# A change to a kernel

A Trainium2 kernel in Tile for eight cores. Each change is traced through the code before it is run; then its result is given, and at the end why.

## The inputs

From the reference program:

~~~python
kernel_name = 'mk_vit_tower_d1_tok_img1024_r4_df9e49'
~~~

The reference program's inputs, by name, type and shape, before any split over the cores:

~~~text
x: bfloat16 [64, 3, 224, 224]
L0_tok_W: bfloat16 [256, 768]
L0_tok_b: bfloat16 [256]
L0_attn_log_A: bfloat16 [256]
L0_attn_W_B: bfloat16 [256, 256]
L0_attn_b_B: bfloat16 [256]
L0_attn_W_C: bfloat16 [256, 256]
L0_attn_b_C: bfloat16 [256]
L0_attn_W_D: bfloat16 [256, 256]
L0_attn_b_D: bfloat16 [256]
L0_attn_log_dt: bfloat16 [1]
L0_ffn_in_proj_w: bfloat16 [768, 256]
L0_ffn_in_proj_b: bfloat16 [768]
L0_ffn_out_proj_w: bfloat16 [256, 256]
L0_ffn_out_proj_b: bfloat16 [256]
L0_ffn_ln1_g: bfloat16 [256]
L0_ffn_ln1_b: bfloat16 [256]
L0_ffn_ln2_g: bfloat16 [256]
L0_ffn_ln2_b: bfloat16 [256]
L0_ffn_wg: bfloat16 [256, 8]
L0_ffn_w1: bfloat16 [8, 256, 1024]
L0_ffn_b1: bfloat16 [8, 1024]
L0_ffn_w2: bfloat16 [8, 1024, 256]
L0_ffn_b2: bfloat16 [8, 256]
~~~

## The kernel

This version passes the check below.

~~~python
import numpy as np
import concourse.bass as bass
import concourse.tile as tile
from concourse import mybir
from concourse.kernels.custom_comms.mesh import (
    tile_mesh_allgather_device,
    tile_mesh_alltoall_device,
)
F32, F16, BF = mybir.dt.float32, mybir.dt.float16, mybir.dt.bfloat16
AF, ALU, AX = mybir.ActivationFunctionType, mybir.AluOpType, mybir.AxisListType
G8 = [list(range(8))]
CAP, NT, NC, NP, NQ = 1568, 196, 26, 13, 208
EPS = 1e-5
GROUPS = [(0, 2), (2, 5), (5, 9), (9, 13)]
def input_shard_spec():
    ax = ("core_a", "core_b", "hbm")
    return {
        "x": (ax, None, None, None),
        "L0_ffn_w1": (ax, None, None),
        "L0_ffn_b1": (ax, None),
        "L0_ffn_w2": (ax, None, None),
        "L0_ffn_b2": (ax, None),
    }
def _consts():
    k = np.arange(128)[:, None]
    m = np.arange(128)[None, :]
    ident = k == m
    row = (k % 64) == (m % 64)
    first = row & (k < 64) & (m >= 64)
    tri = (k < 64) & (k < m % 64)
    dup = (k < 64) & (k == m % 64)
    blk = (k // 64) == (m // 64)
    e01 = (k < 2) & (m >= 0)
    f16 = np.concatenate([ident, row, first, tri, dup, blk, e01, e01, e01, e01], 1).astype(np.float16)
    tab = np.zeros((8, 32), np.float32)
    for c in range(8):
        tab[c, 0:13] = [1.0 if 26 * c + 2 * t < NT else 0.0 for t in range(13)]
        tab[c, 16:24] = [1.0 if cc < c else 0.0 for cc in range(8)]
    return f16, tab
def kernel(tc, ins, outs):
    nc = tc.nc
    V, S, P, T, Q = nc.vector, nc.scalar, nc.gpsimd, nc.tensor, nc.sync
    ins = {k: v[:] for k, v in ins.items()}
    out = outs[0][:]
    big_np, tab_np = _consts()
    big_d = nc.inline_tensor(big_np, name="cst_big")
    tab_d = nc.inline_tensor(tab_np, name="cst_tab")
    hsnd = nc.dram_tensor("hsnd", [8, 8, NC, 256], BF)
    hrcv = nc.dram_tensor("hrcv", [8, 8, NC, 256], BF)
    gdr = nc.dram_tensor("gdr", [4, 32, 128], F16)
    pid = nc.sync.partition_id()
    with tc.sbuf_pool(name="const", bufs=1) as cp:
        A = tc.tile_pool(name="pa", bufs=1)
        ap_ = A.__enter__()
        big = cp.tile([128, 1280], F16, name="big")
        S.dma_start(out=big[:, 0:128], in_=big_d[:, 0:128])
        x = ins["x"]
        xt = []
        for t in range(3):
            n = 3 if t < 2 else 2
            X = ap_.tile([126, 3584], BF, name=f"X{t}")
            xsrc = x[3 * t:3 * t + n].rearrange("i c (gh pr) w -> (i c gh) (pr w)", pr=16)
            for h in range(2):
                Q.dma_start(out=X[0:n * 42, h * 1792:(h + 1) * 1792], in_=xsrc[:, h * 1792:(h + 1) * 1792])
            xt.append(X)
            if t == 0:
                Wsb = ap_.tile([128, 2, 768], BF, name="Wsb")
                S.dma_start(out=Wsb[:], in_=ins["L0_tok_W"].rearrange("(h p) k -> p h k", p=128))
                S.dma_start(out=big[:, 128:1280], in_=big_d[:, 128:1280])
        ident = big[:, 0:128]
        mrow = big[:, 128:256]
        mfirst = big[:, 256:384]
        mtri = big[:, 384:512]
        mdup = big[:, 512:640]
        mblk = big[:, 640:768]
        e01 = big[:, 768:1280]
        def load_rows(name, key, rows, pool=cp):
            t = pool.tile([128, rows // 128, ins[key].shape[-1]], BF, name=name)
            Q.dma_start(out=t[:], in_=ins[key].rearrange("(h p) k -> p h k", p=128))
            return t
        br = cp.tile([128, 3, 256], BF, name="br")
        P.memset(br[:], 0.0)
        def brow(slot, r, key):
            S.dma_start(out=br[r:r + 1, slot, :], in_=ins[key].unsqueeze(0))
        def col(name, key, n, eng):
            t = cp.tile([128, n // 128], BF, name=name)
            src = ins[key]
            src = src if src.ndim == 1 else src[0]
            eng.dma_start(out=t[:], in_=src.rearrange("(h p) -> p h", p=128))
            return t
        def bcast(name, key, n):
            t = cp.tile([128, n], BF, name=name)
            S.dma_start(out=t[:], in_=ins[key].unsqueeze(0).partition_broadcast(128))
            return t
        brow(0, 0, "L0_tok_b")
        brow(1, 0, "L0_attn_b_B")
        brow(2, 0, "L0_attn_b_C")
        brow(2, 1, "L0_attn_b_D")
        ldt = bcast("ldt", "L0_attn_log_dt", 1)
        WB = load_rows("WB", "L0_attn_W_B", 256, ap_)
        WC = load_rows("WC", "L0_attn_W_C", 256, ap_)
        WD = load_rows("WD", "L0_attn_W_D", 256, ap_)
        lAc = col("lAc", "L0_attn_log_A", 256, S)
        b2b = bcast("b2b", "L0_ffn_ln2_b", 256)
        w1 = ap_.tile([128, 2, 1024], BF, name="w1")
        Q.dma_start(out=w1[:], in_=ins["L0_ffn_w1"][0].rearrange("(h p) k -> p h k", p=128))
        w2 = ap_.tile([128, 8, 256], BF, name="w2")
        Q.dma_start(out=w2[:], in_=ins["L0_ffn_w2"][0].rearrange("(h p) k -> p h k", p=128))
        WI = load_rows("WI", "L0_ffn_in_proj_w", 768, ap_)
        WO = load_rows("WO", "L0_ffn_out_proj_w", 256, ap_)
        WG = load_rows("WG", "L0_ffn_wg", 256)
        g1b = bcast("g1b", "L0_ffn_ln1_g", 256)
        b1b = bcast("b1b", "L0_ffn_ln1_b", 256)
        g2b = bcast("g2b", "L0_ffn_ln2_g", 256)
        g1c = col("g1c", "L0_ffn_ln1_g", 256, Q)
        b1nc = col("b1nc", "L0_ffn_ln1_b", 256, Q)
        inb = col("inb", "L0_ffn_in_proj_b", 768, Q)
        eb1 = col("eb1", "L0_ffn_b1", 1024, Q)
        eb2 = col("eb2", "L0_ffn_b2", 256, Q)
        bO = col("bO", "L0_ffn_out_proj_b", 256, Q)
        tab = cp.tile([128, 32], F32, name="tab")
        Q.dma_start(out=tab[:], in_=tab_d[bass.ds(pid, 1), :].partition_broadcast(128))
        identb = cp.tile([128, 128], BF, name="identb")
        V.tensor_copy(out=identb[:], in_=ident)
        nidentb = cp.tile([128, 128], BF, name="nidentb")
        V.tensor_scalar(nidentb[:], ident, -1.0, None, op0=ALU.mult)
        mh = cp.tile([128, 4], F32, name="mh")
        V.memset(mh[:], -0.5)
        def ln_scalars(pool, mv, n, w, tag, std=None):
            r = pool.tile([128, 3, 4], F32, tag=tag, name=tag)
            V.tensor_scalar(r[:n, 2, 0:w], mv[:, :, 1], EPS, None, op0=ALU.add)
            P.tensor_tensor(out=r[:n, 0, 0:w], in0=r[:n, 2, 0:w], in1=mh[:n, 0:w], op=ALU.pow)
            V.scalar_tensor_tensor(r[:n, 1, 0:w], mv[:, :, 0], -1.0, r[:n, 0, 0:w], op0=ALU.mult, op1=ALU.mult)
            if std is not None:
                V.tensor_tensor(out=std, in0=r[:n, 2, 0:w], in1=r[:n, 0, 0:w], op=ALU.mult)
            return r
        Vb = cp.tile([128, NC, 2, 128], F16, name="Vb")
        P.memset(Vb[:], 0.0)
        oh = cp.tile([128, 16, 8], F16, name="oh")
        pref = cp.tile([128, 8], F32, name="pref")
        for e in range(8):
            P.memset(pref[:, e:e + 1], float(8 - e))
        gmp = []
        for g in range(4):
            gt = cp.tile([128, 16, 8], F16, name=f"gmp{g}")
            P.memset(gt[:], 0.0)
            gmp.append(gt)
        zr = cp.tile([128, 64, 2, NC], F16, name="zr")
        hh = cp.tile([128, NP, 256], BF, name="hh")
        W12 = cp.tile([128, 8, 514], F16, name="W12")
        WIT = cp.tile([128, 2, 768], BF, name="WIT")
        WOT = cp.tile([128, 2, 256], BF, name="WOT")
        wgs = cp.tile([128, 2, 8], F16, name="wgs")
        wgb = cp.tile([128, 8], F32, name="wgb")
        obr = cp.tile([128, 2], F32, name="obr")
        B12 = cp.tile([128, 4, 256], F16, name="B12")
        inb32 = cp.tile([128, 6], F32, name="inb32")
        g1c32 = cp.tile([128, 2], F32, name="g1c32")
        with tc.psum_pool(name="psa", bufs=3) as ps, tc.tile_pool(name="wk", bufs=3) as wp:
            def tp(dt=BF):
                return ps.tile([128, 1024], dt, tag="tp", name="tp")
            def mm():
                return ps.tile([128, 512], F32, tag="mm", name="mm", bufs=5)
            WT = ap_.tile([128, 3, 2, 256], BF, name="WT")
            XT = ap_.tile([128, 2, 4768], BF, name="XT")
            V.memset(XT[:, :, 4704:4768], 0.0)
            for q, js in ((0, (0, 1)), (1, (2,))):
                t = tp()
                for a, j in enumerate(js):
                    for h in range(2):
                        for e in range(2):
                            o = ((a * 2 + h) * 2 + e) * 128
                            T.transpose(t[:, o:o + 128], Wsb[:, e, j * 256 + h * 128:j * 256 + h * 128 + 128], identb[:])
                S.copy(out=WT[:, js[0]:js[-1] + 1].rearrange("p j h e -> p (j h e)"), in_=t[:, 0:len(js) * 512])
            def patches(t):
                n = 126 if t < 2 else 84
                XR = ap_.tile([126, 2, 14, 128], BF, name=f"XR{t}")
                for h in range(2):
                    V.tensor_copy(out=XR[:n, h].rearrange("p g (r c) -> p g r c", r=8),
                                  in_=xt[t][:n, h * 1792:(h + 1) * 1792].rearrange("p (r g c) -> p g r c", r=8, g=14))
                for h in range(2):
                    for b in range(2):
                        pt = tp()
                        for w in range(7):
                            T.transpose(pt[:, w * n:(w + 1) * n], XR[:n, h, b * 7 + w, :], identb[:n, :n])
                        dst = XT[:, h, t * 1764:t * 1764 + n * 14].rearrange("p (a g) -> p a g", g=14)[:, :, b * 7:b * 7 + 7]
                        S.copy(out=dst, in_=pt[:, 0:7 * n].rearrange("p (g a) -> p a g", g=7))
            def transposed(dst, src, ro, scale=None):
                for k in range(2):
                    pt = tp()
                    for r in range(ro):
                        T.transpose(pt[:, r * 128:(r + 1) * 128], src[:, r, k * 128:(k + 1) * 128], identb[:])
                    if scale is not None:
                        V.tensor_scalar(dst[:, k, :], pt[:, :ro * 128], scale, None, op0=ALU.mult)
                    else:
                        S.copy(out=dst[:, k, :], in_=pt[:, :ro * 128])
            WBT = ap_.tile([128, 2, 256], BF, name="WBT")
            WDT = ap_.tile([128, 2, 256], BF, name="WDT")
            WCT = ap_.tile([128, 2, 256], F16, name="WCT")
            coef = ap_.tile([128, 2, 2 * NQ], F32, name="coef")
            dt = cp.tile([128, 1], F32, name="dt")
            Ab = cp.tile([128, 2], F32, name="Ab")
            def ssm_weights():
                S.activation(out=dt[:], in_=ldt[:], func=AF.Exp)
                S.activation(out=Ab[:], in_=lAc[:], func=AF.Exp)
                V.tensor_scalar(Ab[:], Ab[:], dt[:], None, op0=ALU.mult)
                S.activation(out=Ab[:], in_=Ab[:], func=AF.Exp, scale=-1.0)
                P.memset(coef[:], 0.0)
                for h in range(2):
                    for i in range(2):
                        c = coef[:, h, i * NQ + 1:(i + 1) * NQ]
                        V.tensor_scalar(c, c, Ab[:, h:h + 1], None, op0=ALU.add)
                transposed(WBT, WB, 2)
                transposed(WDT, WD, 2)
                transposed(WCT, WC, 2, dt[:])
            u = ap_.tile([104, 8, 2, 256], F16, name="u")
            st1 = ap_.tile([104, 8, 2, 2], F32, name="st1")
            std1 = ap_.tile([104, 8, 2], F32, name="std1")
            dstd = ap_.tile([104, 8, 2, 104], F16, name="dstd")
            uT = ap_.tile([128, 2, 8, NQ], F16, name="uT")
            xs = ap_.tile([128, 2, 8, NQ], F16, name="xs")
            zsend = ap_.tile([128, 8, 8, 2, NC], F16, name="zsend")
            hs = ap_.tile([104, 8, 2, 256], BF, name="hs")
            def stats(dst_mv, src, n):
                b6 = wp.tile([128, 6], F32, tag="b6", name="b6", bufs=4)
                V.bn_stats(out=b6[:n, :], in_=src)
                V.bn_aggr(out=dst_mv, in_=b6[:n, :])
            def embed(img):
                m = mm()
                for hf in range(2):
                    o = m[:104, hf * 256:(hf + 1) * 256]
                    T.matmul(o, lhsT=e01[:, 0:104], rhs=br[:, 0, :], start=True, stop=False)
                    for k in range(6):
                        j, h = k % 3, k // 3
                        c0 = img * 588 + hf * 312 + j
                        T.matmul(o, lhsT=XT[:, h, c0:c0 + 310:3], rhs=WT[:, j, h, :], start=False, stop=(k == 5))
                for hf in range(2):
                    o = m[:104, hf * 256:(hf + 1) * 256]
                    stats(st1[:, img, hf, :], o, 104)
                r = ln_scalars(wp, st1[:, img], 104, 2, "ra", std1[:, img, :])
                for hf in range(2):
                    S.activation(out=u[:, img, hf, :], in_=m[:104, hf * 256:(hf + 1) * 256], func=AF.Identity, scale=r[:104, 0, hf:hf + 1], bias=r[:104, 1, hf:hf + 1])
                for hf in range(2):
                    P.tensor_scalar(dstd[:, img, hf, :], ident[:104, :104], std1[:, img, hf:hf + 1], None, op0=ALU.mult)
                t = tp(F16)
                for k in range(2):
                    for hf in range(2):
                        T.transpose(t[:, k * NQ + hf * 104:k * NQ + hf * 104 + 104], u[:, img, hf, k * 128:(k + 1) * 128], ident[:104, :104])
                V.tensor_copy(out=uT[:, :, img, :], in_=t[:, 0:2 * NQ].rearrange("p (k n) -> p k n", k=2))
            def scan(b):
                for h in range(2):
                    m = mm()
                    T.matmul(m[:, 0:2 * NQ], lhsT=br[:, 1, h * 128:(h + 1) * 128], rhs=e01[:, 0:2 * NQ], start=True, stop=False)
                    for k in range(2):
                        T.matmul(m[:, 0:2 * NQ], lhsT=WBT[:, k, h * 128:(h + 1) * 128], rhs=uT[:, k, 2 * b:2 * b + 2, :].rearrange("p a n -> p (a n)"), start=False, stop=(k == 1))
                    V.tensor_tensor_scan(out=xs[:, h, 2 * b:2 * b + 2, :].rearrange("p a n -> p (a n)"), data0=coef[:, h, :], data1=m[:, 0:2 * NQ], initial=0.0, op0=ALU.mult, op1=ALU.add)
            def ssm_out(img):
                m = mm()
                mv = wp.tile([104, 2, 2], F32, tag="mv", name="mv")
                for hf in range(2):
                    o = m[:104, hf * 256:(hf + 1) * 256]
                    n0 = hf * 104
                    T.matmul(o, lhsT=e01[:, 0:104], rhs=br[:, 2, :], start=True, stop=False)
                    T.matmul(o, lhsT=dstd[:, img, hf, :], rhs=u[:, img, hf, :], start=False, stop=False)
                    for k in range(2):
                        T.matmul(o, lhsT=uT[:, k, img, n0:n0 + 104], rhs=WDT[:, k, :], start=False, stop=False)
                    for k in range(2):
                        T.matmul(o, lhsT=xs[:, k, img, n0:n0 + 104], rhs=WCT[:, k, :], start=False, stop=(k == 1))
                for hf in range(2):
                    stats(mv[:, hf, :], m[:104, hf * 256:(hf + 1) * 256], 104)
                r = ln_scalars(wp, mv[:], 104, 2, "ra")
                zs = wp.tile([104, 2, 256], F16, tag="zs", name="zs")
                for hf in range(2):
                    S.activation(out=zs[:, hf, :], in_=m[:104, hf * 256:(hf + 1) * 256], func=AF.Identity, scale=r[:104, 0, hf:hf + 1], bias=r[:104, 1, hf:hf + 1])
                tt = tp(F16)
                for k in range(2):
                    for hf in range(2):
                        T.transpose(tt[:, k * NQ + hf * 104:k * NQ + hf * 104 + 104], zs[:, hf, k * 128:(k + 1) * 128], ident[:104, :104])
                V.tensor_copy(out=zsend[:, :, img].rearrange("p c k n -> p k c n"), in_=tt[:, 0:2 * NQ].rearrange("p (k c n) -> p k c n", k=2, c=8))
                for hf in range(2):
                    S.activation(out=hs[:, img, hf, :], in_=m[:104, hf * 256:(hf + 1) * 256], func=AF.Identity, bias=st1[:, img, hf, 0:1])
                    Q.dma_start(out=hsnd[4 * hf:4 * hf + 4, img], in_=hs[:, img, hf, :])
            def merged():
                V.tensor_copy(out=inb32[:], in_=inb[:])
                V.tensor_copy(out=g1c32[:], in_=g1c[:])
                w1T = ap_.tile([128, 8, 256], BF, name="w1T")
                for q in range(2):
                    t = tp()
                    for k in range(2):
                        for f in range(4):
                            T.transpose(t[:, f * 256 + k * 128:f * 256 + k * 128 + 128], w1[:, k, (q * 4 + f) * 128:(q * 4 + f + 1) * 128], identb[:])
                    S.copy(out=w1T[:, q * 4:q * 4 + 4, :].rearrange("p f d -> p (f d)"), in_=t[:])
                w12m = ap_.tile([128, 514], F16, name="w12m")
                for k in range(2):
                    m = mm()
                    for f in range(8):
                        T.matmul(m[:, 0:256], lhsT=w1T[:, f, k * 128:(k + 1) * 128], rhs=w2[:, f, :], start=(f == 0), stop=(f == 7))
                    V.tensor_scalar(w12m[:, k * 256:(k + 1) * 256], m[:, 0:256], g1c32[:, k:k + 1], None, op0=ALU.mult)
                hb = mm()
                for f in range(8):
                    for k in range(2):
                        T.matmul(hb[:, f:f + 1], lhsT=w1[:, k, f * 128:(f + 1) * 128], rhs=b1nc[:, k:k + 1], start=(k == 0), stop=(k == 1))
                hbT = ap_.tile([128, 8], BF, name="hbT")
                V.tensor_tensor(out=hbT[:], in0=hb[:, 0:8], in1=eb1[:], op=ALU.add)
                for d in range(2):
                    for f in range(8):
                        T.matmul(hb[:, 16 + d:17 + d], lhsT=w2[:, f, d * 128:(d + 1) * 128], rhs=hbT[:, f:f + 1], start=(f == 0), stop=(f == 7))
                V.tensor_tensor(out=w12m[:, 512:514], in0=hb[:, 16:18], in1=eb2[:], op=ALU.add)
                tile_mesh_allgather_device(tc, W12[:], w12m[:], "R p f -> S p R f", replica_groups=G8)
            def attention_weights():
                transposed(WIT, WI, 6)
                transposed(WOT, WO, 2)
                m = mm()
                for f in range(2):
                    for k in range(2):
                        T.matmul(m[:, f:f + 1], lhsT=WOT[:, k, f * 128:(f + 1) * 128], rhs=inb[:, 4 + k:5 + k], start=(k == 0), stop=(k == 1))
                V.tensor_tensor(out=obr[:], in0=m[:, 0:2], in1=bO[:], op=ALU.add)
                for k in range(2):
                    V.tensor_scalar(wgs[:, k, :], WG[:, k, :], g1c32[:, k:k + 1], None, op0=ALU.mult)
                m = mm()
                for k in range(2):
                    T.matmul(m[:, 0:8], lhsT=b1nc[:, k:k + 1].to_broadcast([128, 128]), rhs=WG[:, k, :], start=(k == 0), stop=(k == 1))
                V.tensor_copy(out=wgb[:], in_=m[:, 0:8])
            patches(0)
            for n in range(12):
                if n % 3 == 1 and n < 6:
                    patches(n // 3 + 1)
                if n < 8:
                    embed(n)
                if n == 0:
                    ssm_weights()
                if n % 2 == 0 and 2 <= n < 10:
                    scan(n // 2 - 1)
                if n >= 4:
                    ssm_out(n - 4)
                if n == 5:
                    merged()
                if n == 7:
                    attention_weights()
            tile_mesh_alltoall_device(tc, zr[:].rearrange("p (r l) k n -> p r (l k n)", r=8), zsend[:].rearrange("p c l k n -> p c (l k n)"), replica_groups=G8)
            b12t = ap_.tile([128, 2, 4, 128], F16, name="b12t")
            P.memset(b12t[:], 0.0)
            for d in range(2):
                for t in range(4):
                    P.tensor_copy(out=b12t[:, d, t, t * 8:t * 8 + 8], in_=W12[:, :, 512 + d])
            bt = tp(F16)
            for t in range(4):
                for d in range(2):
                    T.transpose(bt[:, t * 256 + d * 128:t * 256 + d * 128 + 128], b12t[:, d, t, :], ident)
            S.copy(out=B12[:].rearrange("p t d -> p (t d)"), in_=bt[:])
            hin, hout = hsnd[:].rearrange("s l n d -> s (l n d)"), hrcv[:].rearrange("s l n d -> s (l n d)")
            tile_mesh_alltoall_device(tc, hout, hin, "R S F -> S R F", replica_groups=G8)
            for n2 in range(2):
                Q.dma_start(out=hh[n2 * 64:n2 * 64 + 64], in_=hrcv[:].rearrange("r l (t two) d -> two (r l) t d", two=2)[n2])
        A.__exit__(None, None, None)
        with tc.tile_pool(name="pc", bufs=1) as cc, tc.tile_pool(name="wc", bufs=2) as wc, tc.psum_pool(name="psc", bufs=2) as ps:
            def tp16():
                return ps.tile([128, 1024], F16, tag="tp", name="tp16")
            def mm():
                return ps.tile([128, 512], F32, tag="mm", name="mm", bufs=4)
            zl = cc.tile([128, 2, NC, 64], F16, name="zl")
            QT = cc.tile([128, 2, NP * 128], F16, name="QT")
            KT = cc.tile([128, 2, NP * 128], F16, name="KT")
            z1T = cc.tile([128, NP, 2, 128], F16, name="z1T")
            y1 = cc.tile([128, NP, 256], F16, name="y1")
            moe = cc.tile([128, NP, 256], F16, name="moe")
            def inputs(g):
                a, b = GROUPS[g]
                np_ = b - a
                W = np_ * 128
                cols = slice(a * 128, b * 128)
                zv = zr[:].rearrange("p l k n -> p k n l")
                for dst, f0, eng in ((QT, 0, 0), (KT, 2, 1)):
                    for f in range(2):
                        m = mm()
                        for k in range(2):
                            T.matmul(m[:, 0:W], lhsT=WIT[:, k, (f0 + f) * 128:(f0 + f + 1) * 128], rhs=zv[:, k, 2 * a:2 * b], start=(k == 0), stop=(k == 1))
                        if eng == 0:
                            S.activation(out=dst[:, f, cols], in_=m[:, 0:W], func=AF.Identity, bias=inb32[:, f0 + f:f0 + f + 1])
                        else:
                            V.tensor_scalar(dst[:, f, cols], m[:, 0:W], inb32[:, f0 + f:f0 + f + 1], None, op0=ALU.add)
                for n0 in range(2 * a, 2 * b, 4):
                    nn = min(4, 2 * b - n0)
                    m = mm()
                    for n in range(nn):
                        for h2 in range(2):
                            for k in range(2):
                                T.matmul(m[h2 * 64:h2 * 64 + 64, n * 128:(n + 1) * 128], lhsT=zr[:, :, k, n0 + n],
                                         rhs=WIT[:, k, 512:768].rearrange("p (a h d) -> p h a d", a=2, h=2)[:, h2], start=(k == 0), stop=(k == 1))
                    for h2 in range(2):
                        pr = slice(h2 * 64, h2 * 64 + 64)
                        (S.copy if h2 else V.tensor_copy)(out=Vb[pr, n0:n0 + nn, :, h2 * 64:h2 * 64 + 64], in_=m[pr, 0:nn * 128].rearrange("p (n a d) -> p n a d", n=nn, a=2))
            def scores(g):
                a, b = GROUPS[g]
                np_ = b - a
                W = np_ * 128
                sc = ps.tile([128, 2, 512], F32, tag="sc", name="sc", bufs=1)
                for t in range(np_):
                    for n2 in range(2):
                        c0 = (a + t) * 128 + n2 * 64
                        for hp in range(2):
                            for h2 in range(2):
                                pr = slice(h2 * 64, h2 * 64 + 64)
                                T.matmul(sc[n2 * 64:n2 * 64 + 64, h2, (t * 2 + hp) * 64:(t * 2 + hp) * 64 + 64], lhsT=QT[pr, hp, c0:c0 + 64], rhs=KT[pr, hp, c0:c0 + 64], start=True, stop=True)
                mx = wc.tile([128, 2, 8], F32, tag="mx", name="mx")
                sv = sc[:, :, 0:W].rearrange("p h (a m) -> p h a m", m=64)
                V.tensor_reduce(out=mx[:, :, 0:2 * np_], in_=sv, axis=AX.X, op=ALU.max)
                sub = wc.tile([128, 2, 512], F32, tag="sub", name="sub")
                V.tensor_tensor(out=sub[:, :, 0:W].rearrange("p h (a m) -> p h a m", m=64), in0=sv, in1=mx[:, :, 0:2 * np_].unsqueeze(3).to_broadcast([128, 2, 2 * np_, 64]), op=ALU.subtract)
                ex = wc.tile([128, 8, 2, 64], F16, tag="ex", name="ex")
                S.activation(out=ex[:, 0:2 * np_].rearrange("p a h m -> p h a m"), in_=sub[:, :, 0:W].rearrange("p h (a m) -> p h a m", m=64), func=AF.Exp, scale=0.125)
                sm = wc.tile([128, 8, 2], F32, tag="sm", name="sm")
                V.tensor_reduce(out=sm[:, 0:2 * np_], in_=ex[:, 0:2 * np_], axis=AX.X, op=ALU.add)
                V.reciprocal(out=sm[:, 0:2 * np_], in_=sm[:, 0:2 * np_])
                P.tensor_tensor(out=ex[:, 0:2 * np_], in0=ex[:, 0:2 * np_], in1=sm[:, 0:2 * np_].unsqueeze(3).to_broadcast([128, 2 * np_, 2, 64]), op=ALU.mult)
                return ex
            def values(g, ex):
                a, b = GROUPS[g]
                np_ = b - a
                W = np_ * 128
                pt = tp16()
                for q in range(2 * np_):
                    T.transpose(pt[:, q * 128:q * 128 + 128], ex[:, q].rearrange("p h m -> p (h m)"), ident)
                PT = wc.tile([128, 4, 2, 128], F16, tag="PT", name="PT")
                V.tensor_copy(out=PT[:, 0:np_].rearrange("p t a l -> p (t a l)"), in_=pt[:, 0:np_ * 256])
                OT = wc.tile([128, 2, 512], F16, tag="OT", name="OT")
                for hp in range(2):
                    ot = mm()
                    for t in range(np_):
                        for n2 in range(2):
                            T.matmul(ot[:, t * 128 + n2 * 64:t * 128 + n2 * 64 + 64], lhsT=Vb[:, 2 * (a + t) + n2, hp, :], rhs=PT[:, t, hp, n2 * 64:n2 * 64 + 64], start=True, stop=True)
                    S.copy(out=OT[:, hp, 0:W], in_=ot[:, 0:W])
                return OT
            def project(g, OT):
                a, b = GROUPS[g]
                np_ = b - a
                zv = zr[:].rearrange("p l k n -> p k n l")
                for k in range(2):
                    S.activation(out=zl[:, k, 2 * a:2 * b, :], in_=zv[:, k, 2 * a:2 * b], func=AF.Identity, bias=obr[:, k:k + 1])
                for t0 in range(0, np_, 2):
                    tn = min(2, np_ - t0)
                    ao = mm()
                    mv = wc.tile([128, 2, 2], F32, tag="mv", name="mvc")
                    for t in range(t0, t0 + tn):
                        o = ao[:, (t - t0) * 256:(t - t0) * 256 + 256]
                        for k in range(2):
                            T.matmul(o[:, k * 128:(k + 1) * 128], lhsT=zl[:, k, 2 * (a + t):2 * (a + t) + 2, :].rearrange("p n l -> p (n l)"), rhs=ident, start=(k == 0), stop=False)
                        for k in range(2):
                            T.matmul(o, lhsT=OT[:, k, t * 128:(t + 1) * 128], rhs=WOT[:, k, :], start=False, stop=(k == 1))
                    for t in range(t0, t0 + tn):
                        o = ao[:, (t - t0) * 256:(t - t0) * 256 + 256]
                        b6 = wc.tile([128, 6], F32, tag="b6", name="b6c", bufs=4)
                        V.bn_stats(out=b6[:], in_=o)
                        V.bn_aggr(out=mv[:, t - t0, :], in_=b6[:])
                    r = ln_scalars(wc, mv[:, 0:tn], 128, tn, "rc")
                    pz = tp16()
                    for t in range(t0, t0 + tn):
                        z1 = wc.tile([128, 256], F16, tag="z1", name="z1", bufs=6)
                        S.activation(out=z1[:], in_=ao[:, (t - t0) * 256:(t - t0) * 256 + 256], func=AF.Identity, scale=r[:, 0, t - t0:t - t0 + 1], bias=r[:, 1, t - t0:t - t0 + 1])
                        for k in range(2):
                            T.transpose(pz[:, (t - t0) * 256 + k * 128:(t - t0) * 256 + k * 128 + 128], z1[:, k * 128:(k + 1) * 128], ident)
                        P.tensor_tensor(out=y1[:, a + t, :], in0=z1[:], in1=g1b[:], op=ALU.mult)
                        P.tensor_tensor(out=y1[:, a + t, :], in0=y1[:, a + t, :], in1=b1b[:], op=ALU.add)
                    V.tensor_copy(out=z1T[:, a + t0:a + t0 + tn].rearrange("p t k n -> p (t k n)"), in_=pz[:, 0:tn * 256])
            def gating(g):
                a, b = GROUPS[g]
                np_ = b - a
                m = mm()
                for t in range(np_):
                    for k in range(2):
                        T.matmul(m[:, t * 8:t * 8 + 8], lhsT=z1T[:, a + t, k, :], rhs=wgs[:, k, :], start=(k == 0), stop=(k == 1))
                lgs = wc.tile([128, 4, 8], F32, tag="lgs", name="lgs")[:, 0:np_]
                V.tensor_tensor(out=lgs, in0=m[:, 0:np_ * 8].rearrange("p (t e) -> p t e", e=8), in1=wgb[:].unsqueeze(1).to_broadcast([128, np_, 8]), op=ALU.add)
                gm = wc.tile([128, 4], F32, tag="gm", name="gm")[:, 0:np_]
                gmb = gm.unsqueeze(2).to_broadcast([128, np_, 8])
                V.tensor_reduce(out=gm, in_=lgs, axis=AX.X, op=ALU.max)
                V.tensor_tensor(out=lgs, in0=lgs, in1=gmb, op=ALU.subtract)
                eq = wc.tile([128, 4, 8], F32, tag="eq", name="eq")[:, 0:np_]
                V.scalar_tensor_tensor(eq, lgs, 0.0, pref[:].unsqueeze(1).to_broadcast([128, np_, 8]), op0=ALU.is_ge, op1=ALU.mult)
                S.activation(out=lgs, in_=lgs, func=AF.Exp)
                gate = wc.tile([128, 4], F32, tag="gate", name="gate")[:, 0:np_]
                V.tensor_reduce(out=gate, in_=lgs, axis=AX.X, op=ALU.add)
                V.reciprocal(out=gate, in_=gate)
                V.tensor_reduce(out=gm, in_=eq, axis=AX.X, op=ALU.max)
                V.tensor_tensor(out=eq, in0=eq, in1=gmb, op=ALU.is_equal)
                V.tensor_tensor(out=oh[:, a:b, :], in0=eq, in1=tab[:, a:b].unsqueeze(2).to_broadcast([128, np_, 8]), op=ALU.mult)
                V.tensor_tensor(out=gmp[g][:, 0:np_, :], in0=oh[:, a:b, :], in1=gate.unsqueeze(2).to_broadcast([128, np_, 8]), op=ALU.mult)
                gt = tp16()
                T.transpose(gt[:, 0:128], gmp[g][:].rearrange("p t e -> p (t e)"), ident)
                gT = wc.tile([128, 128], F16, tag="gT", name="gT")
                V.tensor_copy(out=gT[:], in_=gt[:, 0:128])
                Q.dma_start(out=gdr[g, 0:np_ * 8], in_=gT[0:np_ * 8, :])
                gb = wc.tile([128, 4, 8, 128], F16, tag="gb", name="gb")
                Q.dma_start(out=gb[:, 0:np_].rearrange("p t e n -> p (t e n)"), in_=gdr[g:g + 1, 0:np_ * 8].rearrange("o a n -> o (a n)").partition_broadcast(128))
                return gT, gb
            def experts(g, gT, gb):
                a, b = GROUPS[g]
                for t in range(b - a):
                    xg = wc.tile([128, 8, 2, 128], F16, tag="xg", name="xg", bufs=3)
                    V.tensor_tensor(out=xg[:].rearrange("p e k n -> p k e n"), in0=z1T[:, a + t].unsqueeze(2).to_broadcast([128, 2, 8, 128]),
                                      in1=gb[:, t].unsqueeze(1).to_broadcast([128, 2, 8, 128]), op=ALU.mult)
                    m = mm()
                    o = m[:, 0:256]
                    T.matmul(o, lhsT=gT[:], rhs=B12[:, t, :], start=True, stop=False)
                    for e in range(8):
                        for k in range(2):
                            T.matmul(o, lhsT=xg[:, e, k, :], rhs=W12[:, e, k * 256:(k + 1) * 256], start=False, stop=(e == 7 and k == 1))
                    S.copy(out=moe[:, a + t, :], in_=o)
                V.tensor_tensor(out=hh[:, a:b, :], in0=hh[:, a:b, :], in1=b2b[:].unsqueeze(1).to_broadcast([128, b - a, 256]), op=ALU.add)
            call = cc.tile([128, 8, 8], F16, name="call")
            def counts():
                m = mm()
                for t in range(NP):
                    T.matmul(m[:, 0:8], lhsT=mrow, rhs=oh[:, t, :], start=(t == 0), stop=(t == NP - 1))
                cnt = cc.tile([128, 8], F16, name="cnt")
                V.tensor_copy(out=cnt[:], in_=m[:, 0:8])
                tile_mesh_allgather_device(tc, call[:], cnt[:], "R p f -> S p R f", replica_groups=G8)
            def keeps():
                loc = mm()
                lv = loc[:, 0:104].rearrange("p (t e) -> p t e", e=8)
                T.matmul(loc[:, 0:104], lhsT=mfirst, rhs=oh[:, 0:NP].rearrange("p t e -> p (t e)"), start=True, stop=False)
                for t in range(NP - 1):
                    T.matmul(lv[:, t + 1:, :], lhsT=mrow, rhs=oh[:, t:t + 1, :].to_broadcast([128, NP - 1 - t, 8]), start=False, stop=False)
                ccm = cc.tile([128, 8, 8], F16, name="ccm")
                V.tensor_tensor(out=ccm[:], in0=call[:], in1=tab[:, 16:24].unsqueeze(2).to_broadcast([128, 8, 8]), op=ALU.mult)
                for c in range(8):
                    T.matmul(lv, lhsT=mtri, rhs=call[:, c:c + 1, :].to_broadcast([128, NP, 8]), start=False, stop=False)
                for c in range(8):
                    T.matmul(lv, lhsT=mdup, rhs=ccm[:, c:c + 1, :].to_broadcast([128, NP, 8]), start=False, stop=(c == 7))
                kq = cc.tile([128, NP, 8], F32, name="kq")
                V.scalar_tensor_tensor(kq[:], lv, float(CAP), oh[:, 0:NP], op0=ALU.is_lt, op1=ALU.mult)
                kp = cc.tile([128, NP], F32, name="kp")
                V.tensor_reduce(out=kp[:], in_=kq[:], axis=AX.X, op=ALU.add)
                return kp
            EX, O, G = {}, {}, {}
            inputs(0)
            inputs(1)
            EX[0] = scores(0)
            for n in range(1, 7):
                if n + 1 < 4:
                    inputs(n + 1)
                if n < 4:
                    EX[n] = scores(n)
                if 0 <= n - 1 < 4:
                    O[n - 1] = values(n - 1, EX[n - 1])
                    project(n - 1, O[n - 1])
                    G[n - 1] = gating(n - 1)
                    if n - 1 == 3:
                        counts()
                if 0 <= n - 3 < 4:
                    experts(n - 3, *G[n - 3])
            kp = keeps()
            every = cc.tile([128, 8, NP, 256], BF, name="every")
            ob = cc.tile([128, NP, 256], BF, name="ob")
            ov = out.rearrange("l (m two) d -> two l m d", two=2)
            for g, (a, b) in enumerate(GROUPS):
                np_ = b - a
                mv = wc.tile([128, 4, 2], F32, tag="mvd", name="mvd")
                vs = []
                for t in range(a, b):
                    v = wc.tile([128, 256], F32, tag="v", name="v", bufs=6)
                    V.scalar_tensor_tensor(v[:], moe[:, t, :], kp[:, t:t + 1], y1[:, t, :], op0=ALU.mult, op1=ALU.add)
                    b6 = wc.tile([128, 6], F32, tag="b6", name="b6d", bufs=4)
                    V.bn_stats(out=b6[:], in_=v[:])
                    V.bn_aggr(out=mv[:, t - a, :], in_=b6[:])
                    vs.append(v)
                r = ln_scalars(wc, mv[:, 0:np_], 128, np_, "rd")
                for t in range(a, b):
                    y = wc.tile([128, 256], BF, tag="y", name="y", bufs=4)
                    S.activation(out=y[:], in_=vs[t - a][:], func=AF.Identity, scale=r[:, 0, t - a:t - a + 1], bias=r[:, 1, t - a:t - a + 1])
                    V.tensor_tensor(out=y[:], in0=y[:], in1=g2b[:], op=ALU.mult)
                    V.tensor_tensor(out=ob[:, t, :], in0=y[:], in1=hh[:, t, :], op=ALU.add)
                tile_mesh_allgather_device(tc, every[:, :, a:b, :].rearrange("p c t d -> p c (t d)"), ob[:, a:b, :].rearrange("p t d -> p (t d)"), "R p f -> S p R f", replica_groups=G8)
                for c in range(8):
                    w = min(b, 7) if c == 7 else b
                    for n2 in range(2):
                        if w > a:
                            (Q if n2 else S).dma_start(out=ov[n2, :, c * NP + a:c * NP + w], in_=every[n2 * 64:n2 * 64 + 64, c, a:w, :])
~~~

## The check

Each version is built for the chip and then run in the instruction-level simulator with its race detector on. The run must end, and the outputs must be finite and agree with the reference within bounds. A version can fail by a data race, a semaphore race, a deadlock, NaN or inf, wrong values, a read of memory that it has not written, or a refusal by the build. The simulator fills memory that was never written with NaN and refuses most reads of bytes that still belong to an earlier tile. Tile gives a tile its slot at its first write; tiles of one tag take their slots in the order in which the code first writes them, while other ready work may be reordered; a deadlock over slots is found when the kernel is built. The race detector takes semaphore waits and drains, with what follows from them, as order. Queue order serves between TensorE's matmuls and transposes, except in the row-tile case below; on another engine it does not order a compute instruction's write after an earlier compute instruction's read, whatever the distance. It also counts as data races, when nothing orders them, two engines on one PSUM bank and 32-partition quadrant, reads included; two matmuls from different row tiles of one tiling mode into one bank and quadrant; and two Pool instructions in which different Q7 cores both read or both write the same 16 partitions, the cores being counted from each operand's start partition. A wait on an engine's compute instruction covers its earlier compute instructions. Most reads of SBUF or PSUM bytes last written under another tensor's name are refused, padding included.

## Change 1, to the kernel above

~~~diff
--- before.py
+++ after.py
@@ -172,19 +172,22 @@
                             o = ((a * 2 + h) * 2 + e) * 128
                             T.transpose(t[:, o:o + 128], Wsb[:, e, j * 256 + h * 128:j * 256 + h * 128 + 128], identb[:])
                 S.copy(out=WT[:, js[0]:js[-1] + 1].rearrange("p j h e -> p (j h e)"), in_=t[:, 0:len(js) * 512])
-            def patches(t):
+            XR = []
+            for t in range(3):
                 n = 126 if t < 2 else 84
-                XR = ap_.tile([126, 2, 14, 128], BF, name=f"XR{t}")
+                xr = ap_.tile([126, 2, 14, 128], BF, name=f"XR{t}")
                 for h in range(2):
-                    V.tensor_copy(out=XR[:n, h].rearrange("p g (r c) -> p g r c", r=8),
+                    V.tensor_copy(out=xr[:n, h].rearrange("p g (r c) -> p g r c", r=8),
                                   in_=xt[t][:n, h * 1792:(h + 1) * 1792].rearrange("p (r g c) -> p g r c", r=8, g=14))
-                for h in range(2):
-                    for b in range(2):
-                        pt = tp()
-                        for w in range(7):
-                            T.transpose(pt[:, w * n:(w + 1) * n], XR[:n, h, b * 7 + w, :], identb[:n, :n])
-                        dst = XT[:, h, t * 1764:t * 1764 + n * 14].rearrange("p (a g) -> p a g", g=14)[:, :, b * 7:b * 7 + 7]
-                        S.copy(out=dst, in_=pt[:, 0:7 * n].rearrange("p (g a) -> p a g", g=7))
+                XR.append(xr)
+            def patches(t, h):
+                n = 126 if t < 2 else 84
+                for b in range(2):
+                    pt = tp()
+                    for w in range(7):
+                        T.transpose(pt[:, w * n:(w + 1) * n], XR[t][:n, h, b * 7 + w, :], identb[:n, :n])
+                    dst = XT[:, h, t * 1764:t * 1764 + n * 14].rearrange("p (a g) -> p a g", g=14)[:, :, b * 7:b * 7 + 7]
+                    (V.tensor_copy if b and t == 0 else S.copy)(out=dst, in_=pt[:, 0:7 * n].rearrange("p (g a) -> p a g", g=7))
             def transposed(dst, src, ro, scale=None):
                 for k in range(2):
                     pt = tp()
@@ -225,7 +228,7 @@
                 b6 = wp.tile([128, 6], F32, tag="b6", name="b6", bufs=4)
                 V.bn_stats(out=b6[:n, :], in_=src)
                 V.bn_aggr(out=dst_mv, in_=b6[:n, :])
-            def embed(img):
+            def embed_a(img):
                 m = mm()
                 for hf in range(2):
                     o = m[:104, hf * 256:(hf + 1) * 256]
@@ -242,6 +245,7 @@
                     S.activation(out=u[:, img, hf, :], in_=m[:104, hf * 256:(hf + 1) * 256], func=AF.Identity, scale=r[:104, 0, hf:hf + 1], bias=r[:104, 1, hf:hf + 1])
                 for hf in range(2):
                     P.tensor_scalar(dstd[:, img, hf, :], ident[:104, :104], std1[:, img, hf:hf + 1], None, op0=ALU.mult)
+            def embed_b(img):
                 t = tp(F16)
                 for k in range(2):
                     for hf in range(2):
@@ -254,7 +258,8 @@
                     for k in range(2):
                         T.matmul(m[:, 0:2 * NQ], lhsT=WBT[:, k, h * 128:(h + 1) * 128], rhs=uT[:, k, 2 * b:2 * b + 2, :].rearrange("p a n -> p (a n)"), start=False, stop=(k == 1))
                     V.tensor_tensor_scan(out=xs[:, h, 2 * b:2 * b + 2, :].rearrange("p a n -> p (a n)"), data0=coef[:, h, :], data1=m[:, 0:2 * NQ], initial=0.0, op0=ALU.mult, op1=ALU.add)
-            def ssm_out(img):
+            ZS = {}
+            def out_a(img):
                 m = mm()
                 mv = wp.tile([104, 2, 2], F32, tag="mv", name="mv")
                 for hf in range(2):
@@ -272,14 +277,18 @@
                 zs = wp.tile([104, 2, 256], F16, tag="zs", name="zs")
                 for hf in range(2):
                     S.activation(out=zs[:, hf, :], in_=m[:104, hf * 256:(hf + 1) * 256], func=AF.Identity, scale=r[:104, 0, hf:hf + 1], bias=r[:104, 1, hf:hf + 1])
+                for hf in range(2):
+                    S.activation(out=hs[:, img, hf, :], in_=m[:104, hf * 256:(hf + 1) * 256], func=AF.Identity, bias=st1[:, img, hf, 0:1])
+                    Q.dma_start(out=hsnd[4 * hf:4 * hf + 4, img], in_=hs[:, img, hf, :])
+                ZS[img] = zs
+            def out_b(img):
+                zs = ZS[img]
                 tt = tp(F16)
                 for k in range(2):
                     for hf in range(2):
                         T.transpose(tt[:, k * NQ + hf * 104:k * NQ + hf * 104 + 104], zs[:, hf, k * 128:(k + 1) * 128], ident[:104, :104])
                 V.tensor_copy(out=zsend[:, :, img].rearrange("p c k n -> p k c n"), in_=tt[:, 0:2 * NQ].rearrange("p (k c n) -> p k c n", k=2, c=8))
-                for hf in range(2):
-                    S.activation(out=hs[:, img, hf, :], in_=m[:104, hf * 256:(hf + 1) * 256], func=AF.Identity, bias=st1[:, img, hf, 0:1])
-                    Q.dma_start(out=hsnd[4 * hf:4 * hf + 4, img], in_=hs[:, img, hf, :])
+            w12m = ap_.tile([128, 514], F16, name="w12m")
             def merged():
                 V.tensor_copy(out=inb32[:], in_=inb[:])
                 V.tensor_copy(out=g1c32[:], in_=g1c[:])
@@ -290,7 +299,6 @@
                         for f in range(4):
                             T.transpose(t[:, f * 256 + k * 128:f * 256 + k * 128 + 128], w1[:, k, (q * 4 + f) * 128:(q * 4 + f + 1) * 128], identb[:])
                     S.copy(out=w1T[:, q * 4:q * 4 + 4, :].rearrange("p f d -> p (f d)"), in_=t[:])
-                w12m = ap_.tile([128, 514], F16, name="w12m")
                 for k in range(2):
                     m = mm()
                     for f in range(8):
@@ -306,7 +314,6 @@
                     for f in range(8):
                         T.matmul(hb[:, 16 + d:17 + d], lhsT=w2[:, f, d * 128:(d + 1) * 128], rhs=hbT[:, f:f + 1], start=(f == 0), stop=(f == 7))
                 V.tensor_tensor(out=w12m[:, 512:514], in0=hb[:, 16:18], in1=eb2[:], op=ALU.add)
-                tile_mesh_allgather_device(tc, W12[:], w12m[:], "R p f -> S p R f", replica_groups=G8)
             def attention_weights():
                 transposed(WIT, WI, 6)
                 transposed(WOT, WO, 2)
@@ -321,23 +328,33 @@
                 for k in range(2):
                     T.matmul(m[:, 0:8], lhsT=b1nc[:, k:k + 1].to_broadcast([128, 128]), rhs=WG[:, k, :], start=(k == 0), stop=(k == 1))
                 V.tensor_copy(out=wgb[:], in_=m[:, 0:8])
-            patches(0)
-            for n in range(12):
-                if n % 3 == 1 and n < 6:
-                    patches(n // 3 + 1)
-                if n < 8:
-                    embed(n)
-                if n == 0:
-                    ssm_weights()
-                if n % 2 == 0 and 2 <= n < 10:
-                    scan(n // 2 - 1)
-                if n >= 4:
-                    ssm_out(n - 4)
-                if n == 5:
-                    merged()
-                if n == 7:
-                    attention_weights()
+            with tc.manual_schedule(engines={mybir.EngineType.PE}):
+                patches(0, 0)
+                patches(0, 1)
+                for n in range(9):
+                    if n < 8:
+                        embed_a(n)
+                    if n == 0:
+                        ssm_weights()
+                    if 1 <= n < 5:
+                        patches((n + 1) // 2, (n + 1) % 2)
+                    if n >= 4:
+                        out_b(n - 4)
+                    if n >= 1:
+                        embed_b(n - 1)
+                    if n >= 3:
+                        out_a(n - 3)
+                    if n >= 2 and n % 2 == 0:
+                        scan(n // 2 - 1)
+                out_b(5)
+                attention_weights()
+                out_a(6)
+                out_a(7)
+                out_b(6)
+                out_b(7)
+                merged()
             tile_mesh_alltoall_device(tc, zr[:].rearrange("p (r l) k n -> p r (l k n)", r=8), zsend[:].rearrange("p c l k n -> p c (l k n)"), replica_groups=G8)
+            tile_mesh_allgather_device(tc, W12[:], w12m[:], "R p f -> S p R f", replica_groups=G8)
             b12t = ap_.tile([128, 2, 4, 128], F16, name="b12t")
             P.memset(b12t[:], 0.0)
             for d in range(2):
~~~

### Trace

1. Hunks in order.
 - `patches` is split: the `XR{t}` VectorE copies move to a loop before it, and `patches(t, h)` now writes one half `h` of `XT`. The second `tp` copy for t == 0 goes to VectorE.
 - `embed` becomes `embed_a` (matmuls, statistics, `u`, `dstd`) and `embed_b` (transposes, `uT`).
 - `ssm_out` becomes `out_a` (matmuls, `zs`, `hs`, `hsnd`) and `out_b` (transposes, `zsend`), with `ZS` carrying the `zs` tiles (tag `zs`, bufs 3).
 - `w12m` is declared earlier. The `W12` allgather moves behind the `zr` alltoall.
 - The driver loop is replaced by a PE `manual_schedule` block of 9 trips plus a tail, in which `attention_weights()` precedes `merged()`.

2. `XR` copies. `xr[:n, h]` is written for all t before any `patches`. X0 and X1 have 126 rows and X2 has 84, matching `n`. `XR[t][:n, h, b * 7 + w, :]` reads what was written under the same tile. Closed.

3. The new copy `(V.tensor_copy if b and t == 0 else S.copy)` reads a bf16 PSUM tile and writes SBUF in bf16. The Trainium skill's PSUM page lets VectorE read PSUM in any dtype, and the output is not in PSUM. Legal. The b = 0 and b = 1 copies read different `tp` tiles, which use different banks while both are live. Closed.

4. Order of `XT` writes against `embed_a` reads. `patches(t, h)` covers columns t*1764 to t*1764 + n*14, that is 0..1763, 1764..3527 and 3528..4703. The memset covers 4704..4767. `embed_a(img)` reads `XT[:, h, c0:c0 + 310:3]` with `c0 = img * 588 + hf * 312 + j`, 104 columns, the last at c0 + 309.
 - img 0: last column 0 + 312 + 2 + 309 = 623. Written by `patches(0, 0)` and `patches(0, 1)`.
 - img 1: last column 1211. Also written.
 - img 2: hf = 1 starts at 1488 + j and ends at 1797 + j, at most 1799. Columns 1764..1799 belong to t = 1. These are the pad tokens 196..207, read from the next image.

5. Is t = 1 complete before `embed_a(2)`? With `patches((n + 1) // 2, (n + 1) % 2)`, n = 1 gives (1, 0), n = 2 gives (1, 1), n = 3 gives (2, 0) and n = 4 gives (2, 1). In trip n = 2, `embed_a(2)` stands before `patches(1, 1)`. The matmuls k = 3..5 with h = 1, hf = 1 therefore read `XT[:, 1, 1764:1800]` when nothing has yet written it. In the code's order the write comes after the read, so the dependency recorded is write-after-read, and reordering cannot put the write first. The bytes lie in a tile of its own name in pool `pa`, never written at that moment. In the earlier version `patches(1)` ran whole at n = 1, ahead of `embed(2)`.

6. Does that read stay harmless, being pad tokens? The affected output partitions are 92..103 of hf = 1. If the matmul took in the simulator's NaN fill, their `u` rows would go NaN, then `uT` for those tokens. `scan(1)` runs images 2 and 3 in one recurrence, with `coef` equal to 0 at the start of image 3. 0 times NaN is NaN, so the state of image 3 would be NaN throughout. The fault would then reach real tokens. For img 5 the last column is 2940 + 623 = 3563, and `patches(2, 1)` at n = 4 precedes it. Only img 2 is struck.

7. Order of `attention_weights()` and `merged()`. `merged` holds `V.tensor_copy(out=inb32[:], in_=inb[:])` and `V.tensor_copy(out=g1c32[:], in_=g1c[:])`, the only writes of those tiles. `attention_weights` reads `V.tensor_scalar(wgs[:, k, :], WG[:, k, :], g1c32[:, k:k + 1], None, op0=ALU.mult)`. Before, `merged()` came at n == 5 and `attention_weights()` at n == 7. Now the tail runs `attention_weights()` first and `merged()` last. The pointer scalar `g1c32` is thus read before its first write in program order. A tile gets its slot at its first write, so at this read `g1c32` has not even been placed. No schedule cures that: the later copy is ordered behind the read. `inb32` is only read in `inputs`, after both, and is unaffected.

8. Remaining PE order: could the fixed order deadlock?
 - `scan(0)` at n = 2 follows `embed_b(1)` in the same trip. `out_a(0)` at n = 3 follows `scan(0)`. `out_a(2)` at n = 5 follows `scan(1)` at n = 4. `scan(3)` at n = 8 follows `embed_b(7)`, and `out_a(6)` and `out_a(7)` come after it.
 - `zs`: image 7 takes the slot of image 4, and `out_b(4)` stands at n = 8, ahead of it. At most zs6 and zs7 overlap.
 - PSUM: 3 `tp` + 5 `mm` banks = 8. Each is emptied by VectorE or ScalarE from data already produced. No cycle appears.

9. `w12m` is written in `merged()`, ahead of the moved allgather, and `W12` is first used by `b12t` after it. `hs` still reads the same `m` within `out_a`. Both close.

10. Weighing. Two faults stand, both certain on every schedule: `g1c32` is read in `attention_weights` before any write, and `XT[:, 1, 1764:1800]` is read by `embed_a(2)` before `patches(1, 1)`. The first concerns a tile without a slot, so it can be met already while the kernel is built. The second would meet bytes that in the simulator still hold the NaN fill. Both are in kind reads of memory not yet written, so the forecast is a failure by such a read, with NaN as the less likely label.

Verdict before the run: it reads memory that it has not written, or goes out of bounds (chance of passing: 2 in 100).

### Result

The version read memory that it had not written, or went out of bounds.

~~~text
concourse.bass_interp.WorkerFailure: Worker process crashed during simulation: 1 (exit code 1), 2 (exit code 1), 3 (exit code 1), 4 (exit code 1), 5 (exit code 1), 6 (exit code 1), 7 (exit code 1), 8 (exit code 1)
Worker 1 raised RuntimeError: Attempt to read data for sbuf tensor g1c32_200 (id: 53) accessed memory that's uninitialized
(The other workers' errors are in this exception's `raised`, and on stderr.)
~~~

## Trying a fix

Step 7 found it: `g1c32_200`, read uninitialised on all eight workers, is the `g1c32` read for `wgs`, ahead of its copy in `merged()`. The copies must precede both users. Step 5's early read of `XT[:, 1, 1764:1800]` needs `patches(1, 1)` moved one trip earlier.

~~~diff
--- before.py
+++ after.py
@@ -291,6 +291,4 @@
             w12m = ap_.tile([128, 514], F16, name="w12m")
             def merged():
-                V.tensor_copy(out=inb32[:], in_=inb[:])
-                V.tensor_copy(out=g1c32[:], in_=g1c[:])
                 w1T = ap_.tile([128, 8, 256], BF, name="w1T")
                 for q in range(2):
@@ -316,4 +314,6 @@
                 V.tensor_tensor(out=w12m[:, 512:514], in0=hb[:, 16:18], in1=eb2[:], op=ALU.add)
             def attention_weights():
+                V.tensor_copy(out=inb32[:], in_=inb[:])
+                V.tensor_copy(out=g1c32[:], in_=g1c[:])
                 transposed(WIT, WI, 6)
                 transposed(WOT, WO, 2)
@@ -337,6 +337,6 @@
                     if n == 0:
                         ssm_weights()
-                    if 1 <= n < 5:
-                        patches((n + 1) // 2, (n + 1) % 2)
+                    if n < 4:
+                        patches((n + 2) // 2, n % 2)
                     if n >= 4:
                         out_b(n - 4)
~~~

`attention_weights()` now writes `g1c32` before its own read and before `merged()`. The patch halves become (1, 0), (1, 1), (2, 0), (2, 1) in trips 0 to 3, so both halves of t = 1 precede `embed_a(2)` and those of t = 2 precede `embed_a(5)`. No tile or byte is added. The remaining risk is a fault in the fixed TensorE order or in the moved allgather that the early stop hid. Chance of passing: 86 in 100.

The patched version passed the check.

The pass confirms both moves together; neither was run alone, nor the patched version on a chip. It cures both early reads by calling each writer before its reader. "on all eight workers" over-reads the message: all eight crashed, but only worker 1's error is printed. "needs `patches(1, 1)` moved one trip earlier" is too strict: calling it before `embed_a(2)` in trip 2 would order that read too.

## Why change 1 failed

The rule is the check's own: no read of memory that the version has not written. A write that stands later in program order can only be ordered behind the read, so no reordering of ready work helps. The original kernel was protected by `merged()` at `n == 5` and `attention_weights()` at `n == 7`, and by `patches(1)` ahead of `embed(2)`. A chip would be harmed: `wgs` would be scaled by stale bytes and feeds the gating (not run).

The trace in hindsight. The forecast was right, and step 7 decided it. Its claim that the tile "has not even been placed" is not borne out: the version was built, and the error was raised during simulation for a named SBUF tensor with an id. Step 10's "it can be met already while the kernel is built" falls with it.

Steps 4 to 6 recount correctly: 1176 + 312 + 2 + 309 = 1799, against a start of 1764 for t = 1. No result shows that second fault by itself; the patched version no longer has it.

To carry over. When helper calls are reordered, list every tile that one helper writes and another reads, and check that the writer is still called first; when a producer is split across trips, check every index each consumer reads, pad tokens included, against the call that writes it, the order within a trip included.
